# A change to a kernel

A Trainium2 kernel in raw Bass. Each change is traced through the code before it is run; then its result is given, and at the end why.

## The inputs

From the reference program:

~~~python
kernel_name = 'mk_seq_postln_d1_jaxref_r8_3e4078'
~~~

The reference program's inputs, by name, type and shape:

~~~text
L0_attn_x: float32 [4, 1024, 128]
L0_attn_Wq: float32 [128, 128]
L0_attn_bq: float32 [128]
L0_attn_Wk: float32 [128, 128]
L0_attn_bk: float32 [128]
L0_attn_Wv: float32 [128, 128]
L0_attn_bv: float32 [128]
L0_attn_Wo: float32 [128, 128]
L0_attn_bo: float32 [128]
L0_ffn_wq: float32 [128, 128]
L0_ffn_wk: float32 [128, 128]
L0_ffn_wv: float32 [128, 128]
L0_ffn_wo: float32 [128, 128]
L0_ffn_w_router: float32 [128, 8]
L0_ffn_wg: float32 [8, 128, 384]
L0_ffn_wu: float32 [8, 128, 384]
L0_ffn_wd: float32 [8, 384, 128]
L0_ffn_g1: float32 [128]
L0_ffn_g2: float32 [128]
~~~

## The kernel

This version passes the check below. Parts that the changes do not touch are left out, as marked.

~~~python
from contextlib import ExitStack
import numpy as np
import concourse.bass as bass
from concourse import mybir
F32 = mybir.dt.float32
F32R = mybir.dt.float32r
BF16 = mybir.dt.bfloat16
I32 = mybir.dt.int32
ALU = mybir.AluOpType
ACT = mybir.ActivationFunctionType
AX = mybir.AxisListType
P = 128
B, T, D = 4, 1024, 128
NT = T // P
H, HD = 16, 8
G, J = 4, 4
HALF = 512
E, HID = 8, 384
HT = HID // P
SCALE = float(HD) ** -0.5
LIN_EPS, RMS_EPS, LN_EPS = 1e-6, 1e-6, 1e-5
LOWEST = -3.0e38
Q_RUNS = ((0, 0, 3), (24, 0, 2), (40, 0, 1))
K_RUNS = ((0, 0, 3), (24, 1, 2), (40, 2, 1))
ROWS = 48
LINEAR_DMAS = 2 * (len(Q_RUNS) + len(K_RUNS)) + 2
STACK_DMAS = LINEAR_DMAS + 2 * (len(Q_RUNS) + len(K_RUNS))
W_QL, W_KL, W_VL, W_OL, W_Q, W_QR, W_K, W_KR, W_V, W_O = (i * D for i in range(10))
C_EYE, C_HEAD, C_RANK = 0, P, P + H
C_WIDTH = C_RANK + NT * E
STEPS = [(qb, kt, kt == 0, kt == 4 * qb + 3) for qb in range(2) for kt in range(4 * qb + 4)]
NS = len(STEPS)
ATT = G * NS
UNITS = 2 * E * HT
CHUNKS = G * NT
def score_pieces():
    out = []
    for qt in range(NT):
        if qt >= 4:
            out += [(qt, (j,), 0, HALF, False, 0) for j in range(J)]
        n = (qt % 4 + 1) * P
        per = HALF // n
        out += [(qt, tuple(range(j, min(j + per, J))), (qt // 4) * HALF, n, True, 1) for j in range(0, J, per)]
    return out
PIECES = score_pieces()
NPC = len(PIECES) + 1
L_TURN, L_OT, L_WO, L_SUM, L_SQ, L_RMS, L_RSB, L_NRM, L_NT, L_ROUTER = 1, 3, 5, 6, 8, 9, 10, 11, 14, 16
SPLIT_AT = (2, 4, 16, 18, 20, 22, 26, 30)
L_LOWER, L_ROUTE, L_ROUTE2, L_GAP, L_WEIGHTS = 15, 17, 20, 23, 25
E_TURN, E_OT, E_WO, E_BIAS, E_STATS, E_AGG, E_RSA, E_RSB, E_MS, E_MSB, E_X1, E_NRM, E_NT = (
    0, 2, 3, 4, 5, 6, 7, 8, 9, 10, 11, 12, 13)
E_ROPE, E_V, E_MAX = 14, 19, 26
A_JOBS = (32, 33, 34, 36, 38, 39, 40, 41, 44, 45, 46)
A_EXP, A_MAX0, A_PHI = 42, 43, 43
E_EARLY = 3
MAX_IN_EXPERTS = 64
A_MAX, MAX_ATT_STEPS = 2, 28
E_FINAL, F_STEPS = 30, 5
def max_plan():
    where = [("experts", n, MAX_IN_EXPERTS * (n - E_MAX + 1) / (UNITS - E_MAX)) for n in range(E_MAX, UNITS)]
    rest = G * len(PIECES) - MAX_IN_EXPERTS
    where += [("attend", n, MAX_IN_EXPERTS + rest * (n + 1 - A_MAX) / MAX_ATT_STEPS) for n in range(A_MAX, A_JOBS[0])]
    plan, done, turn = {}, 0, None
    for phase, n, target in where:
        pieces, finished = [], None
        while done < min(target, G * len(PIECES)) and finished is None:
            g, i = divmod(done, len(PIECES))
            pieces.append((g, i))
            done += 1
            if i == len(PIECES) - 1:
                finished = g
        plan[phase, n] = (turn, pieces, finished)
        turn = finished
        if finished:
            assert phase == "attend" and n + 3 < finished * NS
    assert done == G * len(PIECES) and turn is None
    return plan
PLAN = max_plan()
NOTHING = (None, [], None)
def early_pieces(n):
    return PLAN.get(("experts", n), NOTHING)[1][:E_EARLY]
def late_pieces(n):
    return PLAN.get(("experts", n), NOTHING)[1][E_EARLY:]
def ring_plan():
    items = []
    for phase, n in [("experts", n) for n in range(UNITS)] + [("attend", n) for n in range(A_JOBS[0])]:
        turn, pieces, _ = PLAN.get((phase, n), NOTHING)
        early = E_EARLY if phase == "experts" else 0
        items += [("piece", g, i) for g, i in pieces[:early]]
        items += [("max", turn)] if turn is not None else []
        items += [("piece", g, i) for g, i in pieces[early:]]
        if phase == "attend" and n >= 2 and STEPS[(n - 2) % NS][3]:
            items.append(("out", n))
    return {item: i for i, item in enumerate(items)}
RING = ring_plan()
NR = len(RING)
BANKS = 3
def block_program(nc, x_rows, x_cols, attn_w, cols, rows, consts, consts_b, stack_rows, rope, w_router,
                  wg, wu, wd, out):
    with ExitStack() as ctx:
        def sb(name, shape, dt=F32):
            return ctx.enter_context(nc.sbuf_tensor(name, shape, dt))
        def sem(name):
            return ctx.enter_context(nc.semaphore(name))
        W = sb("W", [P, 10 * D])
        WG = sb("WG", [P, 2, E * HID], F32R)
        WU = sb("WU", [P, 2, E * HID], F32R)
        WD = sb("WD", [P, E * HT, D])
        WR = sb("WR", [P, E])
        COLS = sb("COLS", [P, 4])
        ROWSB = sb("ROWSB", [P, 3 * D])
        CST = sb("CST", [P, C_WIDTH])
        CSTB = sb("CSTB", [P, 2, P], BF16)
        ROPE = sb("ROPE", [P, 2, T])
        XT = sb("XT", [P, T])
        QS = sb("QS", [P, H // 2, T], BF16)
        KS = sb("KS", [P, H, T], BF16)
        PARTS = sb("PARTS", [P, 2, 3, HALF], BF16)
        TERMS = sb("TERMS", [P, 2, HALF])
        SRC = sb("SRC", [P, 2, HALF])
        PHI_QT = sb("PHI_QT", [P, T])
        VL = sb("VL", [P, NT, H, HD + 1])
        VS = sb("VS", [P, NT, H, HD + 1])
        STATE = sb("STATE", [P, NT, H, HD + 1])
        OCOPY = sb("OCOPY", [P, 2, HALF])
        ONORM = sb("ONORM", [P, NT, D])
        X1 = sb("X1", [P, NT, D])
        SUM = sb("SUM", [P, NT, D])
        XAT = sb("XAT", [P, T])
        XN = sb("XN", [P, 2, T], F32R)
        WORK = sb("WORK", [P, 8, HALF])
        MXP = sb("MXP", [P, 2, J, NT])
        NMAX = sb("NMAX", [P, J * NT])
        MREM = sb("MREM", [J * NT, P])
        MPARTS = sb("MPARTS", [J * NT, 3, P], BF16)
        SM = sb("SM", [P, 20, NT])
        BN = sb("BN", [P, NT, 6])
        MV = sb("MV", [P, NT, 2])
        LG = sb("LG", [P, 5, NT, E])
        CW = sb("CW", [P, NT, E])
        PS = ctx.enter_context(nc.psum_tensor("PS", [P, 8, HALF], F32))
        q_parts = nc.dram_tensor("q_parts", (H, 3, HD, T), BF16).ap()
        k_parts = nc.dram_tensor("k_parts", (H, 3, HD, T), BF16).ap()
        max_parts = nc.dram_tensor("max_parts", (3, J, T), BF16).ap()
        weights_loaded, consts_loaded, rope_loaded = sem("weights_loaded"), sem("consts_loaded"), sem("rope_loaded")
        staged = [sem(f"staged_{i}") for i in range(4)]
        weights_split, down_loaded = sem("weights_split"), sem("down_loaded")
        ones_loaded = sem("ones_loaded")
        setup_done, psum_cleared = sem("setup_done"), sem("psum_cleared")
# ... lines 150 to 180 left out
        def by_tile(v):
            return v.rearrange("p (t d) -> p t d", d=D)
        X, PHI_K = by_tile(XT[:, :]), by_tile(XAT[:, :])
        HROWS = by_tile(TERMS[:, :, :].rearrange("p a n -> p (a n)"))
        NRM = by_tile(SRC[:, :, :].rearrange("p a n -> p (a n)"))
        STAGE = WORK[:, 4:8, :]
        eye = CST[:, C_EYE:C_EYE + P]
        head_mask = CST[:, C_HEAD:C_HEAD + H].rearrange("p (h o) -> p h o", o=1)
        rank = CST[:, C_RANK:C_RANK + NT * E].rearrange("p (t e) -> p t e", e=E)
        eye_b, bias_b = CSTB[:, 0, :], CSTB[:, 1, :]
        hidden = WORK[:, 0:6, :].rearrange("p (s h) n -> p s h n", s=2)
        probs = WORK[:, :, :].rearrange("p (s j) n -> p s j n", s=2)
        block = ctx.enter_context(nc.Block())
        def half(n):
            return slice((n % 2) * HALF, (n % 2 + 1) * HALF)
        def tile(t):
            return slice(t * P, (t + 1) * P)
        def queries_of(at):
            qb, kt, _, _ = STEPS[at % NS]
            q0 = max(0, kt - 4 * qb) * P
            return q0, HALF - q0
        def finished_half(at):
            if at < 0 or not STEPS[at % NS][3]:
                return None
            return 8 + 2 * (at // NS) + STEPS[at % NS][0]
        def causal_steps(at):
            return sum(STEPS[a % NS][1] >= 4 * STEPS[a % NS][0] for a in range(at + 1))
        @block.sync
        def _(sp):
            def wait_then(signal, value):
                sp.wait_ge(signal, value)
                sp.sem_inc(sp_waits, 1)
            x_tiles = x_rows.rearrange("(b t p) d -> b p t d", b=B, p=P)
            x_batches = x_cols.rearrange("p (b t) -> b p t", b=B)
            out_tiles = out.rearrange("b (t p) d -> b p t d", p=P)
            q_rows = q_parts.rearrange("(g j o) i d t -> g o (i d) j t", g=G, o=2)
            k_rows = k_parts.rearrange("(g j o) i d t -> g o (i d) j t", g=G, o=2)
            def store_parts(b, which):
                for n in range(4):
                    dst = q_parts if n < 2 else k_parts
                    wait_then(parts_ready, (b * 2 + which) * 4 + n + 1)
                    for i in range(3):
                        part = i if n < 2 else 2 - i
                        sp.dma_start(dst[:, part, :, half(n)],
                                     PARTS[:, n % 2, i, :]).then_inc(parts_stored[n % 2], 16)
            def load_stacks(b, which, free):
                for slot in range(2):
                    wait_then(parts_stored[slot], 48 * ((b * 2 + which) * 2 + 3))
                for g in range(G):
                    if free is not None:
                        wait_then(*free(g))
                    for o in range(2):
                        r = 64 * o
                        for r0, i0, n in Q_RUNS:
                            sp.dma_start(QS[r + r0:r + r0 + n * HD, 2 * g:2 * g + 2, :],
                                         q_rows[g, o, i0 * HD:(i0 + n) * HD]).then_inc(stack_loaded[g], 16)
                        for r0, i0, n in K_RUNS:
                            sp.dma_start(KS[r + r0:r + r0 + n * HD, 4 * g + o:4 * g + o + 3:2, :],
                                         k_rows[g, o, i0 * HD:(i0 + n) * HD]).then_inc(stack_loaded[g], 16)
                        if which == 0:
                            sp.dma_start(QS[r + ROWS:r + ROWS + 3, 2 * g:2 * g + 2, :],
                                         stack_rows[0, :, 0:2, :]).then_inc(stack_loaded[g], 16)
            def load_max(b, g):
                u = b * G + g
                wait_then(mparts_ready, u + 1)
                sp.dma_start(max_parts.rearrange("i j (t q) -> (j t) i q", q=P),
                             MPARTS[:, :, :]).then_inc(mparts_stored, 16)
                wait_then(mparts_stored, 16 * (u + 1))
                src = max_parts.rearrange("i (j o) t -> o i j t", o=2)
                for o in range(2):
                    sp.dma_start(QS[64 * o + ROWS:64 * o + ROWS + 3, 2 * g:2 * g + 2, :],
                                 src[o]).then_inc(max_loaded[g], 16)
            def load_xt(b):
                wait_then(x_used, b)
                sp.dma_start(XT[:, :], x_batches[b]).then_inc(xt_loaded, 16)
            def load_x(b):
                wait_then(xt_used, b + 1)
                sp.dma_start(X, x_tiles[b]).then_inc(x_loaded, 16)
            def softmax_inputs(b):
                store_parts(b, 1)
                load_stacks(b, 1, lambda g: (lpv_done, (b + 1) * CHUNKS))
                load_max(b, 0)
            def stage_weights(e):
                if e >= 4:
                    wait_then(weights_split, e - 3)
                sp.dma_start(STAGE[:, e % 4, 0:HID], (wg if e < E else wu)[e % E]).then_inc(staged[e % 4], 16)
            def attend(b):
                for g in range(1, G):
                    load_max(b, g)
            def batch(b, more):
                attend(b)
                store_parts(b + 1, 0)
                load_stacks(b + 1, 0, lambda g: (pv_done, b * ATT + (g + 1) * NS))
                load_x(b + 1)
                softmax_inputs(b + 1)
                if more:
                    load_xt(b + 2)
                store(b)
            def store(b):
                wait_then(out_ready, b + 1)
                sp.dma_start(out_tiles[b], SUM[:, :, :]).then_inc(out_stored, 16)
            sp.dma_start(XT[:, :], x_batches[0]).then_inc(xt_loaded, 16)
            sp.dma_start(W[:, :], attn_w).then_inc(weights_loaded, 16)
            sp.dma_start(COLS[:, :], cols).then_inc(weights_loaded, 16)
            sp.dma_start(ROWSB[:, :], rows).then_inc(consts_loaded, 16)
            sp.dma_start(CST[:, :], consts).then_inc(consts_loaded, 16)
            sp.dma_start(CSTB[:, :, :], consts_b.rearrange("a p n -> p a n")).then_inc(consts_loaded, 16)
            sp.dma_start(WR[:, :], w_router).then_inc(consts_loaded, 16)
            store_parts(0, 0)
            sp.wait_ge(setup_done, 1)
            sp.dma_start(KS[ROWS:ROWS + 3, 0:H:2, :], stack_rows[1]).then_inc(ones_loaded, 16)
            sp.dma_start(KS[64 + ROWS:64 + ROWS + 3, 1:H:2, :], stack_rows[1]).then_inc(ones_loaded, 16)
            load_stacks(0, 0, None)
            for e in range(4):
                stage_weights(e)
            sp.dma_start(ROPE[:, :, :], rope.rearrange("a p t -> p a t")).then_inc(rope_loaded, 16)
            load_x(0)
            for e in range(4, 2 * E):
                stage_weights(e)
            sp.dma_start(WD[:, :, :], wd.rearrange("e (t p) d -> p (e t) d", p=P)).then_inc(down_loaded, 16)
            softmax_inputs(0)
            load_xt(1)
            with sp.Fori(0, B - 2) as b:
                batch(b, True)
            batch(B - 2, False)
            attend(B - 1)
            store(B - 1)
            sp.wait_ge(out_stored, 16 * B + 16)
        @block.tensor
        def _(pe):
            def project(b, r, first):
                bank = 5 + r % 2
                if r < 4:
                    if r == 0:
                        pe.wait_ge(xt_loaded, 16 * (b + 1))
                        if not first:
                            pe.wait_ge(ring_read, b * NR)
                    if r >= 2:
                        pe.wait_ge(proj_read, b * 4 + r - 1)
                    w = W[:, W_QL:W_QL + D] if r < 2 else W[:, W_KL:W_KL + D]
                    nc.tensor.matmul(PS[:, bank, :], w, XT[:, half(r)], start=True, stop=True).then_inc(proj_full, 1)
                elif r < 8:
                    if r < 6:
                        pe.wait_ge(proj_read, b * 4 + r - 1)
                    else:
                        pe.wait_ge(nat_added, b * 4 + r - 5)
                    for m in range(2):
                        last = nc.tensor.matmul(PS[:, bank, m * 256:m * 256 + 256], XT[:, tile(2 * (r - 4) + m)],
                                                W[:, W_KL:W_KL + 2 * D], start=True, stop=True)
                    last.then_inc(nat_full, 1)
                else:
                    if r == 8:
                        pe.wait_ge(kv_inputs, b + 1)
                        pe.sem_inc(xt_used, 1)
                    if r == 10:
                        pe.wait_ge(kv_added, b * 3 + 1)
                    tiles = range(3 * (r - 8), min(3 * (r - 8) + 3, NT - 1))
                    for m, t in enumerate(tiles):
                        last = nc.tensor.matmul(PS[:, bank, m * 144:m * 144 + 144], PHI_K[:, t, :],
                                                VL[:, t, :, :], start=True, stop=True)
                    last.then_inc(kv_full, 1)
            def linear_scores(b, n):
                g, c = n // NT, n % NT
                if c == 0:
                    pe.wait_ge(stack_loaded[g], 16 * (b * STACK_DMAS + LINEAR_DMAS))
                if n >= 3:
                    pe.wait_ge(ls_copied, b * CHUNKS + n - 2)
                for j in range(J):
                    last = nc.tensor.matmul(PS[:, n % 3, j * P:(j + 1) * P], KS[:, 4 * g + j, tile(c)],
                                            QS[:, 2 * g + j // 2, tile(c)], start=True, stop=True)
                last.then_inc(ls_full, 1)
            def linear_outputs(b, n, first):
                g, c = n // NT, n % NT
                u = n // 4
                cols = slice((c % 4) * P, (c % 4 + 1) * P)
                pe.wait_ge(ls_masked, b * CHUNKS + n + 1)
                if c % 4 == 0:
                    if u >= 2:
                        pe.wait_ge(o_copied, b * 16 + u - 1)
                    elif u == 0 and not first:
                        pe.wait_ge(o_copied, b * 16)
                for j in range(J):
                    last = nc.tensor.matmul(PS[32 * j:32 * j + HD + 1, 4 + u % 2, cols], VL[:, c, 4 * g + j, :],
                                            WORK[:, n % 4, tile(j)], start=True, stop=(c == 0),
                                            tile_position=(0, 32 * j))
                if c:
                    for j in range(J):
                        last = nc.tensor.matmul(PS[32 * j:32 * j + HD + 1, 4 + u % 2, cols],
                                                STATE[:, c, 4 * g + j, :], PHI_QT[:, tile(c)],
                                                start=False, stop=True, tile_position=(0, 32 * j))
                last.then_inc(lpv_done, 1)
            def turn_outputs(b, u, item=None):
                pe.wait_ge(o_copied, b * 16 + u + 1)
                if item is None:
                    pe.wait_ge(o_normed, b * 16 + u + 1)
                bank = 7 if item is None else ring_bank(b, item)
                for t in range(4):
                    last = nc.tensor.transpose(PS[:, bank, tile(t)], OCOPY[:, u % 2, tile(t)], eye)
                last.then_inc(o_turned, 1)
            def turn_rows(src, banks, full):
                for t in range(NT):
                    last = nc.tensor.transpose(PS[:, banks[t // 4], tile(t % 4)], src[:, t, :], eye)
                    if t % 4 == 3:
                        last.then_inc(full, 1)
            def rows_times(src, w, banks, full):
                for t in range(NT):
                    last = nc.tensor.matmul(PS[:, banks[t // 4], tile(t % 4)], src[:, tile(t)], w,
                                            start=True, stop=True)
                    if t % 4 == 3:
                        last.then_inc(full, 1)
# ... lines 391 to 408 left out
            def ring_bank(b, item):
                idx = RING[item]
                if idx >= BANKS:
                    pe.wait_ge(ring_read, b * NR + idx - BANKS + 1)
                return 5 + idx % BANKS
# ... lines 414 to 428 left out
            def turn_max(b, g):
                if g is None:
                    return
                pe.wait_ge(negmax_ready, b * G + g + 1)
                bank = ring_bank(b, ("max", g))
                nc.tensor.transpose(PS[0:J * NT, bank, 0:P], NMAX[:, :], eye).then_inc(piece_full, 1)
            def prepare(b, n, first):
                if n == E_TURN:
                    turn_outputs(b, 7)
                if n == E_OT:
                    pe.wait_ge(o_normed, b * 16 + 9)
                    if not first:
                        pe.wait_ge(router_read, b)
                    turn_rows(ONORM, (5, 6), lot_full)
                if n == E_WO:
                    pe.wait_ge(lot_copied, b * 2 + 2)
                    rows_times(XAT, W[:, W_OL:W_OL + D], (5, 6), lwo_full)
                if n == E_NT:
                    pe.wait_ge(lnormed, b + 1)
                    turn_rows(NRM, (5, 6), lnt_full)
                if E_ROPE <= n < E_ROPE + 4:
                    m = n - E_ROPE
                    if m == 0:
                        pe.wait_ge(lnt_copied, b * 2 + 2)
                    else:
                        pe.wait_ge(rope_read, b * 4 + m)
                    w, wr = (W_Q, W_QR) if m < 2 else (W_K, W_KR)
                    nc.tensor.matmul(PS[:, 5, :], W[:, w:w + D], XAT[:, half(m)], start=True, stop=True)
                    nc.tensor.matmul(PS[:, 6, :], W[:, wr:wr + D], XAT[:, half(m)],
                                     start=True, stop=True).then_inc(rope_full, 1)
                if n == E_V:
                    pe.wait_ge(rope_read, b * 4 + 4)
                    rows_times(XAT, W[:, W_V:W_V + D], (5, 6), v_full)
                if first:
                    max_pieces(b, early_pieces(n))
                turn_max(b, PLAN.get(("experts", n), NOTHING)[0])
                max_pieces(b, late_pieces(n))
# ... lines 466 to 475 left out
            def values(b, at):
# ... lines 477 to 481 left out
                if first:
                    if at == 0:
                        pe.wait_ge(y_read, b * 2 * E + 2 * E)
                    else:
                        pe.wait_ge(o_copied, b * 16 + 8 + 2 * g + qb)
                for j in range(J):
# ... lines 488 to 491 left out
            def attend(b, beside):
                for at in range(ATT):
                    if at % NS == 0:
                        pe.wait_ge(max_loaded[at // NS], 32 * (b + 1))
                    turn, pieces, _ = PLAN.get(("attend", at), NOTHING)
                    scores(b, at, 0)
                    early = 0 if turn is not None else (len(pieces) + 1) // 3
                    late = 0 if turn is not None else early + (len(pieces) - early + 1) // 2
                    max_pieces(b, pieces[:early])
                    scores(b, at, 1)
                    max_pieces(b, pieces[early:late])
                    if at:
                        values(b, at - 1)
                    turn_max(b, turn)
                    max_pieces(b, pieces[late:])
                    if finished_half(at - 2) is not None:
                        turn_outputs(b, finished_half(at - 2), ("out", at) if ("out", at) in RING else None)
                    if beside and at in A_JOBS:
                        project(b + 1, A_JOBS.index(at), False)
                values(b, ATT - 1)
            def gate_up(b, n, pieces):
# ... lines 513 to 515 left out
                bank = 2 * (n % 2)
                cols = slice(e * HID + ht * P, e * HID + (ht + 1) * P)
                for w, dst in ((WG, bank), (WU, bank + 1)):
                    if w is WU:
# ... lines 520 to 525 left out
            def down(b, m):
                pe.wait_ge(hid_done, b * UNITS + 3 * m + 3)
                pe.wait_ge(y_read, b * 2 * E + 2 * E + m)
                for t in range(4):
                    for ht in range(HT):
                        last = nc.tensor.matmul(PS[:, 4, tile(t)], hidden[:, m % 2, ht, tile(t)],
                                                WD[:, (m % E) * HT + ht, :], start=(ht == 0), stop=(ht == HT - 1))
                last.then_inc(y_full, 1)
            def linear(b, soft):
                pe.wait_ge(state_done, b + 1)
                for n in range(CHUNKS):
                    linear_scores(b, n)
                    if n >= 2:
                        linear_outputs(b, n - 2, not soft)
                    if n % 4 == 3 and n > 4:
                        turn_outputs(b, n // 4 - 1)
                    if soft:
                        soft_output(b - 1, n)
                linear_outputs(b, CHUNKS - 2, not soft)
                linear_outputs(b, CHUNKS - 1, not soft)
            def experts(b, beside):
                pe.wait_ge(lower_ready, b + 1)
                for n in range(UNITS):
                    gate_up(b, n, early_pieces(n) if beside else [])
                    if n % HT == 1 and n > HT:
                        down(b, n // HT - 1)
                    if beside:
                        prepare(b + 1, n, False)
                down(b, 2 * E - 1)
            pe.wait_ge(psum_cleared, 1)
            pe.wait_ge(weights_loaded, 16 * 2)
            for r in range(len(A_JOBS)):
                project(0, r, True)
            pe.wait_ge(ones_loaded, 32)
            pe.wait_ge(consts_loaded, 16 * 4)
            linear(0, False)
            for n in range(UNITS):
                prepare(0, n, True)
            pe.wait_ge(weights_split, 2 * E)
            pe.wait_ge(down_loaded, 16)
            with pe.Fori(0, B - 1) as b:
# ... lines 567 to 574 left out
        def _(act):
            def part(b, n, second):
                job = (b - 1) * 4 + n
                if second:
                    act.wait_ge(rem_done, job + 1)
                    nc.scalar.copy(PARTS[:, n % 2, 1, :], SRC[:, n % 2, :]).then_inc(part2_done, 1)
                else:
                    act.wait_ge(rope_added, job + 1)
                    act.wait_ge(parts_stored[n % 2], 48 * ((b * 2 + 1) * 2 + n // 2 + 1))
                    nc.scalar.copy(PARTS[:, n % 2, 0, :], SRC[:, n % 2, :]).then_inc(part1_done, 1)
            def project(b, r):
                if r < 4:
                    act.wait_ge(proj_full, b * 4 + r + 1)
                    if r >= 2:
                        act.wait_ge(phi_done, b * 4 + r - 1)
                    nc.scalar.activation(TERMS[:, r % 2, :], PS[:, 5 + r % 2, :], ACT.Exp,
                                         bias=COLS[:, r // 2:r // 2 + 1]).then_inc(phi_exp, 1)
            def natural_exp(b):
                act.wait_ge(nat_added, b * 4 + 4)
                nc.scalar.activation(NRM, PHI_K, ACT.Exp).then_inc(nat_exp, 1)
            def copy_outputs(u, bank):
                nc.scalar.copy(OCOPY[:, u % 2, :], PS[:, bank, :]).then_inc(o_copied, 1)
            def copy_turned(b, dst, banks, full, done, scale=None):
                for n in range(2):
                    act.wait_ge(full, b * 2 + n + 1)
                    if scale is None:
                        nc.scalar.copy(dst[:, half(n)], PS[:, banks[n], :]).then_inc(done, 1)
                    else:
                        nc.scalar.activation(dst[:, half(n)], PS[:, banks[n], :], ACT.Copy,
                                             scale=scale).then_inc(done, 1)
# ... lines 605 to 617 left out
            def linear(b, soft):
                for n in range(CHUNKS):
                    act.wait_ge(ls_full, b * CHUNKS + n + 1)
                    if n >= 4:
                        act.wait_ge(lpv_done, b * CHUNKS + n - 3)
                    nc.scalar.copy(WORK[:, n % 4, :], PS[:, n % 3, :]).then_inc(ls_copied, 1)
                    if n % 4 == 1 and n > 4:
                        act.wait_ge(lpv_done, b * CHUNKS + n - 1)
                        copy_outputs(n // 4 - 1, 4 + (n // 4 - 1) % 2)
                    if soft:
                        soft_output(b - 1, n)
                act.wait_ge(lpv_done, b * CHUNKS + CHUNKS)
                copy_outputs(7, 5)
            def prepare(b, n, first):
                if n == E_OT:
                    copy_turned(b, XAT, (5, 6), lot_full, lot_copied)
                if n == E_NT:
                    copy_turned(b, XAT, (5, 6), lnt_full, lnt_copied, COLS[:, 2:3])
                if E_ROPE < n <= E_ROPE + 4 and not first:
                    part(b, n - E_ROPE - 1, False)
                if E_ROPE + 1 < n <= E_ROPE + 5 and not first:
                    part(b, n - E_ROPE - 2, True)
                if n == E_V:
                    act.wait_ge(v_full, b * 2 + 2)
                    for m in range(2):
                        last = nc.scalar.copy(VS[:, 4 * m:4 * m + 4, :, 0:HD],
                                              PS[:, 5 + m, :].rearrange("p (t h e) -> p t h e", t=4, h=H))
                    last.then_inc(v_copied, 1)
            def attend(b, beside):
                for at in range(ATT):
                    _, n = queries_of(at)
                    for pair in range(2):
                        act.wait_ge(st_full, b * 2 * ATT + 2 * at + pair + 1)
                        if at >= 2 and pair == 0:
                            act.wait_ge(pv_done, b * G * NS + at - 1)
                        nc.scalar.activation(probs[:, at % 2, 2 * pair:2 * pair + 2, 0:n],
                                             PS[:, 2 * pair:2 * pair + 2, 0:n], ACT.Exp,
                                             scale=SCALE).then_inc(exp_done, 1)
                    if finished_half(at - 1) is not None:
                        act.wait_ge(pv_done, b * G * NS + at)
                        copy_outputs(finished_half(at - 1), 4)
                    if beside and at in A_JOBS:
                        project(b + 1, A_JOBS.index(at))
                    if beside and at == A_EXP:
                        natural_exp(b + 1)
                act.wait_ge(pv_done, b * G * NS + ATT)
                copy_outputs(15, 4)
            def weigh_expert(b, m):
                tb, e = m // E, m % E
                act.wait_ge(y_full, b * 2 * E + m + 1)
                act.wait_ge(expert_added, b * 2 * E + 2 * E + m - 1)
                for t in range(4):
                    last = nc.scalar.activation(OCOPY[:, m % 2, tile(t)], PS[:, 4, tile(t)], ACT.Copy,
                                                scale=CW[:, 4 * tb + t, e:e + 1])
                last.then_inc(y_read, 1)
# ... lines 673 to 679 left out
                        prepare(b + 1, n, False)
                    elif n == 2:
                        soft_output(b, L_GAP)
                    if n % HT == 2 and n > HT:
                        weigh_expert(b, n // HT - 1)
                weigh_expert(b, 2 * E - 1)
            act.wait_ge(weights_loaded, 16 * 2)
            for r in range(4):
                project(0, r)
            natural_exp(0)
            linear(0, False)
            for n in range(UNITS):
                prepare(0, n, True)
            with act.Fori(0, B - 1) as b:
                attend(b, True)
                linear(b + 1, True)
                experts(b, True)
            attend(B - 1, False)
            for n in (L_OT, L_SQ, L_NT):
                soft_output(B - 1, n)
            experts(B - 1, False)
        @block.gpsimd
        def _(pool):
            def wait_then(signal, value):
                pool.wait_ge(signal, value)
                pool.sem_inc(pool_waits, 1)
            def rest(b, n, second):
                job = (b - 1) * 4 + n
                if second:
                    pool.wait_ge(part2_done, job + 1)
                    nc.gpsimd.tensor_tensor(PARTS[:, n % 2, 2, :], SRC[:, n % 2, :], PARTS[:, n % 2, 1, :],
                                            ALU.subtract).then_inc(parts_ready, 1)
                else:
                    pool.wait_ge(part1_done, job + 1)
                    nc.gpsimd.tensor_tensor(SRC[:, n % 2, :], SRC[:, n % 2, :], PARTS[:, n % 2, 0, :],
                                            ALU.subtract).then_inc(rem_done, 1)
            def causal(v, heads, done):
                pool.affine_select(out=v, in_=v, compare_op=ALU.is_ge, fill=0.0, base=0,
                                   pattern=[[0, heads], [1, P]], channel_multiplier=-1).then_inc(done, 1)
            def linear(b):
                for n in range(CHUNKS):
                    wait_then(ls_copied, b * CHUNKS + n + 1)
                    causal(WORK[:, n % 4, :].rearrange("p (j q) -> p j q", j=J), J, ls_masked)
            def prepare(b, n):
                if 2 <= n < 6:
                    rest(b, n - 2, True)
                if n < 4:
                    pool.wait_ge(rope_read, b * 4 + n + 1)
                    if n >= 2:
                        pool.wait_ge(parts_ready, (b * 2 + 1) * 4 + n - 1)
                    nc.gpsimd.tensor_tensor(SRC[:, n % 2, :], TERMS[:, 0, :], TERMS[:, 1, :],
                                            ALU.add).then_inc(rope_added, 1)
                if 1 <= n < 5:
                    rest(b, n - 1, False)
            def experts(b, beside):
                for n in range(UNITS):
                    if beside and E_ROPE <= n < E_ROPE + 6:
                        prepare(b + 1, n - E_ROPE)
                    if n % HT == 2 and n > HT:
                        add_expert(b, n // HT - 1)
                add_expert(b, 2 * E - 1)
            def add_expert(b, m):
                tb = m // E
                rows = SUM[:, 4 * tb:4 * tb + 4, :]
                pool.wait_ge(y_read, b * 2 * E + 2 * E + m + 1)
                pool.wait_ge(expert_added, b * 2 * E + 2 * E + m)
                nc.gpsimd.tensor_tensor(rows, rows, by_tile(OCOPY[:, m % 2, :]), ALU.add).then_inc(expert_added, 1)
            def attend(b):
                for at in range(ATT):
                    qb, kt, _, _ = STEPS[at % NS]
                    if kt >= 4 * qb:
                        for pair in range(2):
                            wait_then(exp_done, b * 2 * ATT + 2 * at + pair + 1)
                            causal(probs[:, at % 2, 2 * pair:2 * pair + 2, 0:P], 2, p_masked)
            pool.memset(QS[:, :, :], 0.0)
            pool.memset(KS[:, :, :], 0.0)
            pool.drain().then_inc(setup_done, 1)
            linear(0)
            with pool.Fori(0, B - 1) as b:
                attend(b)
                linear(b + 1)
                experts(b, True)
            attend(B - 1)
            experts(B - 1, False)
        @block.vector
        def _(dve):
            def seed(y, v):
                nc.vector.tensor_scalar(y.bitcast(I32), v.bitcast(I32), -0.5, float(0x5F3759DF), ALU.mult, ALU.add)
                dve.drain()
            def newton(y, v, t):
                nc.vector.tensor_tensor(t, y, y, ALU.mult)
                dve.drain()
                nc.vector.scalar_tensor_tensor(t, t, -0.5, v, ALU.mult, ALU.mult)
                dve.drain()
                nc.vector.scalar_tensor_tensor(y, t, 1.5, y, ALU.add, ALU.mult)
                dve.drain()
            def wide(v, n):
                return v.rearrange("p (t o) -> p t o", o=1).to_broadcast([P, NT, n])
            def four(t, n):
                return t[:, 4 * n:4 * n + 4, :]
            def rows_of(bank):
                return PS[:, bank, :].rearrange("p (t d) -> p t d", d=D)
            def split(b, which, n):
                src = PHI_QT[:, half(n)] if which == 0 and n < 2 else SRC[:, n % 2, :]
                parts, rem = PARTS[:, n % 2], SRC[:, n % 2, :]
                dve.wait_ge(parts_stored[n % 2], 48 * ((b * 2 + which) * 2 + n // 2 + 1))
                nc.vector.tensor_copy(parts[:, 0, :], src)
                dve.drain()
                nc.vector.tensor_tensor(rem, src, parts[:, 0, :], ALU.subtract)
                dve.drain()
                nc.vector.tensor_copy(parts[:, 1, :], rem)
                dve.drain()
                nc.vector.tensor_tensor(parts[:, 2, :], rem, parts[:, 1, :], ALU.subtract)
                dve.drain().then_inc(parts_ready, 1)
            def project(b, r):
                bank = 5 + r % 2
                if r < 4:
                    phi = PHI_QT[:, half(r)] if r < 2 else SRC[:, r % 2, :]
                    dve.wait_ge(phi_exp, b * 4 + r + 1)
                    nc.vector.tensor_scalar(phi, PS[:, bank, :], COLS[:, r // 2:r // 2 + 1], 0.0, ALU.add, ALU.max)
                    dve.drain().then_inc(proj_read, 1)
                    nc.vector.scalar_tensor_tensor(phi, TERMS[:, r % 2, :], 1.0, phi, ALU.min, ALU.add)
                    dve.drain().then_inc(phi_done, 1)
                elif r < 8:
                    dve.wait_ge(nat_full, b * 4 + r - 3)
                    for m in range(2):
                        t = 2 * (r - 4) + m
                        src = PS[:, bank, m * 256:m * 256 + 256]
                        nc.vector.tensor_tensor(PHI_K[:, t, :], src[:, 0:D], ROWSB[:, 0:D], ALU.add)
                        nc.vector.tensor_tensor(VL[:, t, :, 0:HD], src[:, D:2 * D].rearrange("p (h e) -> p h e", h=H),
                                                ROWSB[:, D:2 * D].rearrange("p (h e) -> p h e", h=H), ALU.add)
                    dve.drain().then_inc(nat_added, 1)
                else:
                    dve.wait_ge(kv_full, b * 3 + r - 7)
                    for m, t in enumerate(range(3 * (r - 8), min(3 * (r - 8) + 3, NT - 1))):
                        src = PS[:, bank, m * 144:m * 144 + 144].rearrange("p (h e) -> p h e", h=H)
                        nc.vector.tensor_tensor(STATE[:, t + 1, :, :], src, head_mask.to_broadcast([P, H, HD + 1]),
                                                ALU.mult)
                        dve.drain()
                        if t:
                            nc.vector.tensor_tensor(STATE[:, t + 1, :, :], STATE[:, t + 1, :, :], STATE[:, t, :, :],
                                                    ALU.add)
                            dve.drain()
                    dve.drain().then_inc(kv_added, 1)
                    if r == 10:
                        dve.sem_inc(state_done, 1)
                if 1 <= r < 5:
                    split(b, 0, r - 1)
            def natural_relu(b):
                dve.wait_ge(nat_exp, b + 1)
                nc.vector.tensor_scalar(PHI_K, PHI_K, 0.0, None, ALU.max)
                dve.drain()
            def natural_phi():
                nc.vector.scalar_tensor_tensor(PHI_K, NRM, 1.0, PHI_K, ALU.min, ALU.add)
                dve.drain().then_inc(kv_inputs, 1)
            def norm_outputs(b, u, eps, item=None):
                g, qb = u % 8 // 2, u % 2
                bank = 7 if item is None else 5 + RING[item] % BANKS
                src = PS[:, bank, :].rearrange("p (t j c) -> p t j c", t=4, j=J)
                den = SM[:, 6:8, :].rearrange("p a b -> p (a b)").rearrange("p (t j o) -> p t j o", t=4, o=1)
                dve.wait_ge(o_turned, b * 16 + u + 1)
                if eps:
                    nc.vector.tensor_scalar(den, src[:, :, :, HD:HD + 1], eps, None, ALU.add)
                    dve.drain()
                    nc.vector.reciprocal(den, den)
                else:
                    nc.vector.reciprocal(den, src[:, :, :, HD:HD + 1])
                dve.drain()
# ... lines 848 to 853 left out
            def layer_stats(src, tiles):
                for t in tiles:
                    nc.vector.bn_stats(BN[:, t, :], src[:, t, :])
                dve.drain()
            def layer_variance(var, tiles):
                for t in tiles:
                    nc.vector.bn_aggr(MV[:, t, :], BN[:, t, :])
                dve.drain()
                nc.vector.tensor_scalar(var, MV[:, tiles[0]:tiles[-1] + 1, 1], LN_EPS, None, ALU.add)
                dve.drain()
            def layer_apply(dst, src, rstd, tiles):
                for t in tiles:
                    nc.vector.tensor_scalar(dst[:, t, :], src[:, t, :], MV[:, t, 0:1], rstd[:, t:t + 1],
                                            ALU.subtract, ALU.mult)
                dve.drain()
            def prepare(b, n, first):
                var, rstd, tmp, ms, rms = (SM[:, i, :] for i in range(14, 19))
                if n == E_TURN:
                    norm_outputs(b, 7, LIN_EPS)
                if n == E_WO:
                    dve.wait_ge(x_loaded, 16 * (b + 1))
                    for m in range(2):
                        dve.wait_ge(lwo_full, b * 2 + m + 1)
                        nc.vector.tensor_tensor(four(X1, m), rows_of(5 + m), four(X, m), ALU.add)
                    dve.drain().then_inc(x_used, 1)
                if n == E_BIAS:
                    nc.vector.tensor_tensor(X1[:, :, :], X1[:, :, :],
                                            ROWSB[:, 2 * D:3 * D].rearrange("p (o d) -> p o d", o=1).to_broadcast([P, NT, D]),
                                            ALU.add)
                    dve.drain()
                if n == E_STATS:
                    layer_stats(X1, range(NT))
                if n == E_AGG:
                    layer_variance(var, range(NT))
                if n == E_RSA:
                    seed(rstd, var)
                    newton(rstd, var, tmp)
                if n == E_RSB:
                    newton(rstd, var, tmp)
                    newton(rstd, var, tmp)
                if n == E_MS:
                    nc.vector.tensor_tensor(tmp, rstd, rstd, ALU.mult)
                    dve.drain()
                    nc.vector.tensor_tensor(ms, tmp, MV[:, :, 1], ALU.mult)
                    dve.drain()
                    nc.vector.tensor_scalar(ms, ms, RMS_EPS, None, ALU.add)
                    dve.drain()
                    seed(rms, ms)
                    newton(rms, ms, tmp)
                if n == E_MSB:
                    newton(rms, ms, tmp)
                    newton(rms, ms, tmp)
                if n == E_X1:
                    layer_apply(X1, X1, rstd, range(NT))
                if n == E_NRM:
                    nc.vector.tensor_tensor(NRM, X1[:, :, :], wide(rms, D), ALU.mult).then_inc(lnormed, 1)
                if E_ROPE <= n < E_ROPE + 4:
                    m = n - E_ROPE
                    dve.wait_ge(rope_full, b * 4 + m + 1)
                    if m and not first:
                        dve.wait_ge(rope_added, (b - 1) * 4 + m)
                    nc.vector.tensor_tensor(TERMS[:, 0, :], PS[:, 5, :], ROPE[:, 0, half(m)], ALU.mult)
                    nc.vector.tensor_tensor(TERMS[:, 1, :], PS[:, 6, :], ROPE[:, 1, half(m)],
                                            ALU.mult).then_inc(rope_read, 1)
                    if first:
                        dve.drain()
                        nc.vector.tensor_tensor(SRC[:, m % 2, :], TERMS[:, 0, :], TERMS[:, 1, :], ALU.add)
                        dve.drain()
                        split(b, 1, m)
                turn, _, finished = PLAN.get(("experts", n), NOTHING)
                if first:
                    maxima(b, None, early_pieces(n), None)
                maxima(b, turn, late_pieces(n), finished)
            def maxima(b, turned, pieces, finished):
# ... lines 928 to 939 left out
                for g, i in pieces:
# ... lines 941 to 943 left out
                    bank = 5 + RING["piece", g, i] % BANKS
                    src = PS[:, bank, 0:n * len(heads)].rearrange("p (m k) -> p m k", k=n)
                    nc.vector.tensor_reduce(MXP[:, slot, heads[0]:heads[0] + len(heads), qt], src,
                                            AX.X, ALU.max).then_inc(ring_read, 1)
                if finished is not None:
# ... lines 949 to 954 left out
            def attend(b, beside):
                for at in range(ATT):
                    maxima(b, *PLAN.get(("attend", at), NOTHING))
                    if finished_half(at - 2) is not None:
                        norm_outputs(b, finished_half(at - 2), 0.0, ("out", at) if ("out", at) in RING else None)
                    if beside:
                        if at in A_JOBS:
                            project(b + 1, A_JOBS.index(at))
                        if at == A_MAX0:
                            natural_relu(b + 1)
                        if at == A_PHI:
                            natural_phi()
            def soft_output(b, n):
# ... lines 968 to 1018 left out
                if n == L_WEIGHTS:
# ... lines 1020 to 1030 left out
                    dve.drain()
            def split_weights(e):
                w, cols, stage = WG if e < E else WU, slice(e % E * HID, (e % E + 1) * HID), STAGE[:, e % 4, 0:HID]
                dve.wait_ge(staged[e % 4], 16 * (e // 4 + 1))
                nc.vector.tensor_copy(w[:, 0, cols], stage)
                dve.drain()
                nc.vector.tensor_tensor(w[:, 1, cols], stage, w[:, 0, cols], ALU.subtract)
                dve.drain().then_inc(weights_split, 1)
            def linear(b, soft):
                for n in range(CHUNKS):
                    if not soft and n in SPLIT_AT:
                        for e in range(SPLIT_AT.index(n) * 2, SPLIT_AT.index(n) * 2 + 2):
                            split_weights(e)
                    if n % 4 == 3 and n > 4:
                        norm_outputs(b, n // 4 - 1, LIN_EPS)
                    if soft:
                        soft_output(b - 1, n)
            def experts(b, beside):
                def last_norm(b, half, step):
                    tiles = range(4 * half, 4 * half + 4)
                    var, rstd, tmp = (SM[:, i, 4 * half:4 * half + 4] for i in (1, 2, 3))
                    if step == 0:
                        dve.wait_ge(expert_added, b * 2 * E + 2 * E + (half + 1) * E)
                        layer_stats(SUM, tiles)
                    if step == 1:
                        layer_variance(var, tiles)
                        seed(rstd, var)
                    if step == 2:
                        newton(rstd, var, tmp)
                        newton(rstd, var, tmp)
                    if step == 3:
                        newton(rstd, var, tmp)
                    if step == 4:
                        layer_apply(SUM, SUM, SM[:, 2, :], tiles)
                        if half == 1:
                            dve.drain().then_inc(out_ready, 1)
                for n in range(UNITS):
                    if beside:
                        maxima(b + 1, None, early_pieces(n), None)
                    dve.wait_ge(silu_done, b * UNITS + n + 1)
                    nc.vector.tensor_tensor(hidden[:, n // HT % 2, n % HT, :], WORK[:, 6 + n % 2, :],
                                            PS[:, 2 * (n % 2) + 1, :], ALU.mult).then_inc(hid_done, 1)
                    if not beside and n < 3:
                        soft_output(b, (L_ROUTE, L_ROUTE2, L_WEIGHTS)[n])
                    if E_FINAL <= n < E_FINAL + F_STEPS:
                        last_norm(b, 0, n - E_FINAL)
                    if beside:
                        prepare(b + 1, n, False)
                for step in range(F_STEPS):
                    last_norm(b, 1, step)
            for bank in (5, 4):
                nc.vector.memset(PS[:, bank, :], 0.0)
            dve.drain().then_inc(psum_cleared, 1)
            nc.vector.memset(VL[:, :, :, :], 1.0)
            nc.vector.memset(VS[:, :, :, :], 1.0)
            nc.vector.memset(MXP[:, :, :, :], LOWEST)
            dve.drain()
            dve.sem_inc(o_normed, 1)
            dve.sem_inc(parts_stored[0], 48)
            dve.sem_inc(parts_stored[1], 48)
            dve.sem_inc(y_read, 2 * E)
            dve.sem_inc(expert_added, 2 * E)
            dve.sem_inc(out_stored, 16)
            dve.wait_ge(weights_loaded, 16 * 2)
            for r in range(4):
                project(0, r)
            dve.wait_ge(consts_loaded, 16 * 4)
            for r in range(4, 8):
                project(0, r)
            natural_relu(0)
            natural_phi()
            for r in range(8, len(A_JOBS)):
                project(0, r)
            linear(0, False)
            dve.wait_ge(rope_loaded, 16)
            for n in range(UNITS):
                prepare(0, n, True)
            with dve.Fori(0, B - 1) as b:
                attend(b, True)
                linear(b + 1, True)
                experts(b, True)
            attend(B - 1, False)
            for n in (L_TURN, L_WO, L_SUM, L_RMS, L_RSB, L_NRM, L_LOWER):
                soft_output(B - 1, n)
            experts(B - 1, False)
def rope_tables():
    inv_freq = 1.0 / 10000.0 ** (np.arange(0, HD, 2, dtype=np.float32) / HD)
    freqs = np.einsum("i,j->ij", np.arange(T, dtype=np.float32), inv_freq)
    emb = np.concatenate([freqs, freqs], axis=-1)
    sign = np.where(np.arange(HD) < HD // 2, -1.0, 1.0).astype(np.float32)
    cos, sin = np.cos(emb), np.sin(emb) * sign
    return np.stack([np.tile(cos.T, (H, 1)), np.tile(sin.T, (H, 1))]).astype(np.float32)
def kernel(**inputs):
    import ml_dtypes
    import concourse.bacc as bacc
    from concourse.bass_utils import run_bass_kernel_spmd
    a = {k: np.asarray(v) for k, v in inputs.items()}
    turn = np.array([h * HD + (d + HD // 2) % HD for h in range(H) for d in range(HD)])
    x = a["L0_attn_x"].reshape(B * T, D)
    bf16 = ml_dtypes.bfloat16
    consts = np.concatenate([
        np.eye(P, dtype=np.float32),
        (np.arange(P)[:, None] // HD == np.arange(H)[None, :]).astype(np.float32),
        np.tile(np.arange(E, 0, -1, dtype=np.float32), (P, NT)),
    ], axis=1)
    causal = np.where(np.arange(P)[None, :] <= np.arange(P)[:, None], 0.0, -1e30)
    arrays = {
        "x_rows": x,
        "x_cols": x.T,
        "attn_w": np.concatenate([
            a["L0_attn_Wq"].T, a["L0_attn_Wk"].T, a["L0_attn_Wv"].T, a["L0_attn_Wo"].T,
            a["L0_ffn_wq"], a["L0_ffn_wq"][:, turn], a["L0_ffn_wk"], a["L0_ffn_wk"][:, turn],
            a["L0_ffn_wv"], a["L0_ffn_wo"]], axis=1),
        "cols": np.stack([a["L0_attn_bq"], a["L0_attn_bk"], a["L0_ffn_g1"], a["L0_ffn_g2"]], axis=1),
        "rows": np.tile(np.concatenate([a["L0_attn_bk"], a["L0_attn_bv"], a["L0_attn_bo"]]), (P, 1)),
        "consts": consts,
        "consts_b": np.stack([np.eye(P), causal]).astype(bf16),
        "stack_rows": np.stack([np.zeros((3, H // 2, T)), np.ones((3, H // 2, T))]).astype(bf16),
        "rope": rope_tables(),
        "w_router": a["L0_ffn_w_router"],
        "wg": a["L0_ffn_wg"],
        "wu": a["L0_ffn_wu"],
        "wd": a["L0_ffn_wd"],
    }
    arrays = {k: np.ascontiguousarray(v) for k, v in arrays.items()}
    nc = bacc.Bacc("TRN2", target_bir_lowering=False, num_devices=1)
    args = [nc.dram_tensor(f"in_{k}", v.shape, mybir.dt.from_np(v.dtype), kind="ExternalInput").ap()
            for k, v in arrays.items()]
    out = nc.dram_tensor("out", (B, T, D), F32, kind="ExternalOutput").ap()
    block_program(nc, *args, out)
    r = run_bass_kernel_spmd(nc, [{f"in_{k}": v for k, v in arrays.items()}], core_ids=[0])
    return r.results[0]["out"]
~~~

## The check

Each version is built for the chip and then run in the instruction-level simulator with its race detector on. The run must end, and the outputs must be finite and agree with the reference within bounds. A version can fail by a data race, a semaphore race, a deadlock, NaN or inf, wrong values, a read of memory that it has not written, or a refusal by the build. The simulator fills memory that was never written with NaN and refuses most reads of bytes that still belong to an earlier tile. The race detector takes semaphore waits and drains, with what follows from them, as order. Queue order serves between TensorE's matmuls and transposes, except in the row-tile case below; on another engine it does not order a compute instruction's write after an earlier compute instruction's read, whatever the distance. It also counts as data races, when nothing orders them, two engines on one PSUM bank and 32-partition quadrant, reads included; two matmuls from different row tiles of one tiling mode into one bank and quadrant; and two Pool instructions in which different Q7 cores both read or both write the same 16 partitions, the cores being counted from each operand's start partition. A wait on an engine's compute instruction covers its earlier compute instructions. Most reads of SBUF or PSUM bytes last written under another tensor's name are refused, padding included.

## Change 1, to the kernel above

~~~diff
--- before.py
+++ after.py
@@ -45,7 +45,7 @@
 PIECES = score_pieces()
 NPC = len(PIECES) + 1
 L_TURN, L_OT, L_WO, L_SUM, L_SQ, L_RMS, L_RSB, L_NRM, L_NT, L_ROUTER = 1, 3, 5, 6, 8, 9, 10, 11, 14, 16
-SPLIT_AT = (2, 4, 16, 18, 20, 22, 26, 30)
+SPLIT_AT = (2, 4)
 L_LOWER, L_ROUTE, L_ROUTE2, L_GAP, L_WEIGHTS = 15, 17, 20, 23, 25
 E_TURN, E_OT, E_WO, E_BIAS, E_STATS, E_AGG, E_RSA, E_RSB, E_MS, E_MSB, E_X1, E_NRM, E_NT = (
     0, 2, 3, 4, 5, 6, 7, 8, 9, 10, 11, 12, 13)
@@ -260,10 +260,6 @@
                 store_parts(b, 1)
                 load_stacks(b, 1, lambda g: (lpv_done, (b + 1) * CHUNKS))
                 load_max(b, 0)
-            def stage_weights(e):
-                if e >= 4:
-                    wait_then(weights_split, e - 3)
-                sp.dma_start(STAGE[:, e % 4, 0:HID], (wg if e < E else wu)[e % E]).then_inc(staged[e % 4], 16)
             def attend(b):
                 for g in range(1, G):
                     load_max(b, g)
@@ -291,12 +287,8 @@
             sp.dma_start(KS[ROWS:ROWS + 3, 0:H:2, :], stack_rows[1]).then_inc(ones_loaded, 16)
             sp.dma_start(KS[64 + ROWS:64 + ROWS + 3, 1:H:2, :], stack_rows[1]).then_inc(ones_loaded, 16)
             load_stacks(0, 0, None)
-            for e in range(4):
-                stage_weights(e)
             sp.dma_start(ROPE[:, :, :], rope.rearrange("a p t -> p a t")).then_inc(rope_loaded, 16)
             load_x(0)
-            for e in range(4, 2 * E):
-                stage_weights(e)
             sp.dma_start(WD[:, :, :], wd.rearrange("e (t p) d -> p (e t) d", p=P)).then_inc(down_loaded, 16)
             softmax_inputs(0)
             load_xt(1)
@@ -751,10 +743,18 @@
                         for pair in range(2):
                             wait_then(exp_done, b * 2 * ATT + 2 * at + pair + 1)
                             causal(probs[:, at % 2, 2 * pair:2 * pair + 2, 0:P], 2, p_masked)
+            def stage_weights(e):
+                if e >= 4:
+                    pool.wait_ge(weights_split, e - 3)
+                pool.dma_start(STAGE[:, e % 4, 0:HID], (wg if e < E else wu)[e % E]).then_inc(staged[e % 4], 16)
             pool.memset(QS[:, :, :], 0.0)
             pool.memset(KS[:, :, :], 0.0)
             pool.drain().then_inc(setup_done, 1)
+            for e in range(4):
+                stage_weights(e)
             linear(0)
+            for e in range(4, 2 * E):
+                stage_weights(e)
             with pool.Fori(0, B - 1) as b:
                 attend(b)
                 linear(b + 1)
@@ -1104,6 +1104,9 @@
             linear(0, False)
             dve.wait_ge(rope_loaded, 16)
             for n in range(UNITS):
+                if n == E_V + 1:
+                    for e in range(2 * len(SPLIT_AT), 2 * E):
+                        split_weights(e)
                 prepare(0, n, True)
             with dve.Fori(0, B - 1) as b:
                 attend(b, True)
~~~

### Trace

1. Hunks in order.
 - `SPLIT_AT` shrinks to `(2, 4)`.
 - SP's `stage_weights` helper goes, with its `weights_split` waits (`wait_then`, hence `sp_waits` increments).
 - SP's two staging loops go.
 - Pool gains `stage_weights` with plain `pool.wait_ge`: e=0..3 before `linear(0)`, e=4..15 after it. It touches `STAGE` = `WORK[:, 4:8, :]` and `staged[e % 4]`.
 - DVE calls `split_weights(e)` for e=4..15 at n == 20 of the first prepare loop, touching WG, WU and `weights_split`.

2. Coverage. In DVE `linear(0, False)`, n=2 gives e=0,1 and n=4 gives e=2,3. At n=20, `range(2 * len(SPLIT_AT), 2 * E)` is 4..15. All 16 splits occur once in ascending order, so `weights_split` ends at 16, which PE's `pe.wait_ge(weights_split, 2 * E)` needs.

3. Can Pool overwrite a stage slot still being read? For e=4, slot 0, Pool waits for `weights_split` 1. The increment sits on the drain after both DVE reads of slot 0. Middle, e=9: slot 1, wait 6, reached after the split of e=5. Last, e=15: slot 3, wait 12, reached after e=11. Each reuse is ordered by that wait.

4. Can DVE read before the data lands? `dve.wait_ge(staged[e % 4], 16 * (e // 4 + 1))` gives 16 for e=0, 32 for e=4, 48 for e=9, 64 for e=15. A slot's next DMA is issued only after the previous split, so its semaphore never covers two transfers in flight. The Trainium skill's DMA page says only the full 16 means landed; every threshold is a full multiple. The semaphore question closes too.

5. Is there a wait cycle? Pool queues e=0..3 and runs `linear(0)`, which needs ACT, PE and SP's stacks. SP needs `setup_done`, incremented before the DMAs. DVE reaches chunk 4 with no need beyond e=3. After `linear(0)` Pool issues e=4..7 and stops at e=8 for `weights_split` 5. DVE reaches n=20 through rope steps that use DVE's own additions when `first` is true, so Pool is not needed. It splits e=4, freeing e=8; e=11 frees e=15. PE may run ahead, but the max pieces start at `E_MAX` = 26. No loop of waits appears.

6. Who else uses WORK 4..7 in this longer interval? ACT's linear writes `WORK[:, n % 4, :]`, slots 0..3, and Pool masks those. The next users are `probs` in `attend(0)`. ACT's exp waits on `st_full`, and PE enters its Fori after `weights_split` 16. ACT's write to slots 4..7 thus follows the last DVE read. Pool's `causal` on probs waits for `exp_done`. Experts' hidden tiles come later.

7. Did SP's removed waits order anything? `load_x(0)` still waits `xt_used`, sent after PE sees `kv_inputs`. `load_xt(1)` waits `x_used`. The `store_parts(0, 1)` writes to q_parts and k_parts could meet reads of `load_stacks(0, 0)`: the first one waits for `parts_ready` 5, from DVE's split at n=14, behind `rope_full`. PE issued that after waiting on `stack_loaded` for g=0..3 in `linear(0)`, so the reads are complete. The softmax stacks wait for `lpv_done` 32. WD and ROPE have no earlier readers; `down_loaded` and `rope_loaded` guard them.

8. Are WG and WU safe? DVE writes each column range once; PE reads after `weights_split` 16. The first n=20 insertion shares no TERMS, SRC or PARTS bytes with the rope splits finished at n=17, nor PSUM.

9. Is the Pool DMA legal? Source `wg[e]` and destination `[128, 384]` are both 4-byte F32, without transpose or PSUM. It is SWDGE, whose rings need 16 KiB per partition. Summing allocations: through KS 130928 bytes, through STATE 163184, through WORK 208240, total 212336. The usable space is about 208 KiB, about 212,800 bytes, so only about 500 bytes remain beside the ring. At most four such transfers are outstanding. The skill's port-lock warning for DVE perf modes concerns delay here; semaphores carry the order.

10. Omitted bodies (`maxima`, `scores`, `gate_up`, `soft_output`) are not guessed at; nothing printed places WORK 4..7 in the prologue prepare. The riskiest new access is Pool's DMA into a recycled STAGE slot, closed by `pool.wait_ge(weights_split, e - 3)`; the late splits close against probs through PE's wait for 16. The forecast is a pass.

Verdict before the run: it passes the check (chance of passing: 90 in 100).

### Result

The version passed the check.

## Why change 1 passed

A near version deadlocked:

~~~text
DeadlockException: Deadlock detected!
simulate(): machine quiescent with 40 timeline(s) still parked — deadlock:
  core 0 I-1363: parked on SemWait { wait: SyncWait { sync_type: semaphore, id: 161, ant_name: Some("rope_read"), wait_mode: sem_ge_imm, wait_value: Some(4), wait_reg: None }, receive_overhead_ns: 29 }
  core 0 I-175: parked on SemWait { wait: SyncWait { sync_type: semaphore, id: 107, ant_name: Some("weights_split"), wait_mode: sem_ge_imm, wait_value: Some(9), wait_reg: None }, receive_overhead_ns: 0 }
[cut]
~~~

From that version to this one:

~~~diff
--- before.py
+++ after.py
@@ -46,5 +46,5 @@
 NPC = len(PIECES) + 1
 L_TURN, L_OT, L_WO, L_SUM, L_SQ, L_RMS, L_RSB, L_NRM, L_NT, L_ROUTER = 1, 3, 5, 6, 8, 9, 10, 11, 14, 16
-SPLIT_AT = (22, 25, 28, 31)
+SPLIT_AT = (2, 4)
 L_LOWER, L_ROUTE, L_ROUTE2, L_GAP, L_WEIGHTS = 15, 17, 20, 23, 25
 E_TURN, E_OT, E_WO, E_BIAS, E_STATS, E_AGG, E_RSA, E_RSB, E_MS, E_MSB, E_X1, E_NRM, E_NT = (
@@ -261,8 +261,4 @@
                 load_stacks(b, 1, lambda g: (lpv_done, (b + 1) * CHUNKS))
                 load_max(b, 0)
-            def stage_weights(e):
-                if e >= 4:
-                    wait_then(weights_split, e - 3)
-                sp.dma_start(STAGE[:, e % 4, 0:HID], (wg if e < E else wu)[e % E]).then_inc(staged[e % 4], 16)
             def attend(b):
                 for g in range(1, G):
@@ -292,10 +288,6 @@
             sp.dma_start(KS[64 + ROWS:64 + ROWS + 3, 1:H:2, :], stack_rows[1]).then_inc(ones_loaded, 16)
             load_stacks(0, 0, None)
-            for e in range(4):
-                stage_weights(e)
             sp.dma_start(ROPE[:, :, :], rope.rearrange("a p t -> p a t")).then_inc(rope_loaded, 16)
             load_x(0)
-            for e in range(4, 2 * E):
-                stage_weights(e)
             sp.dma_start(WD[:, :, :], wd.rearrange("e (t p) d -> p (e t) d", p=P)).then_inc(down_loaded, 16)
             softmax_inputs(0)
@@ -752,8 +744,16 @@
                             wait_then(exp_done, b * 2 * ATT + 2 * at + pair + 1)
                             causal(probs[:, at % 2, 2 * pair:2 * pair + 2, 0:P], 2, p_masked)
+            def stage_weights(e):
+                if e >= 4:
+                    pool.wait_ge(weights_split, e - 3)
+                pool.dma_start(STAGE[:, e % 4, 0:HID], (wg if e < E else wu)[e % E]).then_inc(staged[e % 4], 16)
             pool.memset(QS[:, :, :], 0.0)
             pool.memset(KS[:, :, :], 0.0)
             pool.drain().then_inc(setup_done, 1)
+            for e in range(4):
+                stage_weights(e)
             linear(0)
+            for e in range(4, 2 * E):
+                stage_weights(e)
             with pool.Fori(0, B - 1) as b:
                 attend(b)
~~~

The easiest break is a cycle through SP. The DVE splits of e=4..15 sit at n=20, behind the rope splits at n=14..17. The one with m=2 waits `parts_stored[n % 2]` for 48*4 = 192. The seed and the two stores of `store_parts(0, 0)` give 144, so SP must run `store_parts(0, 1)` first.

In the near version SP staged the weights before that call. Its four `SPLIT_AT` entries gave 8 splits in `linear`, and e=8 waited for n=20. SP's `wait_then(weights_split, e - 3)` at e=12 asks for 9, the value in the message. DVE likely parked at m=2, after its third `rope_read`; the message shows a wait for `rope_read` 4, which fits PE at `E_V`.

Here `pool.wait_ge(weights_split, e - 3)` stands on Pool, which the first prepare does not need. SP passes `load_x(0)` and the WD load and serves `parts_ready` 5 onward. DVE reaches n=20 and splits e=4..15, which frees Pool's slots. The first kernel was protected by eight `SPLIT_AT` entries: all 16 splits ran in `linear`. The rule comes from the code: an in-order queue must not block ahead of work its waker needs.

The trace in hindsight. The forecast was right. Step 5 decided it: Pool may block because the first prepare does not use Pool. Step 5 is incomplete: it never sets out DVE's wait for `parts_stored` 192 on SP at m=2, the edge that closed the near version's cycle. Step 7 follows SP through `load_x(0)` to `parts_ready` 5, but for data order, not for this cycle. Steps 3, 4 and 9 recount correctly, including 212336 bytes. The result settles the simulator's view of slot reuse; a run on the chip is not run. Step 10 sets the omitted bodies aside, and step 6 rests its `st_full` order partly on the left-out `scores`.

To carry over. When work is moved later on one engine, list every wait that engine passes before the new place, and check that no queue serving those waits blocks first on the moved work.
